# Delta-rule linear attention with short convolution and output gate, plus routed feed-forward

A Trainium2 kernel in raw Bass, and a series of changes to it. Each change is traced through the code, then its result is given.

The kernel normalises and projects the input, applies a short causal convolution with SiLU to queries, keys and values, and stores the results through staging tiles in `arena` to DRAM. A scan over `NSUP` = 32 super-chunks of `C` = 16 steps then loads two alternating slots of `KQf`, `KRf`, `BVf` and `Af` and works through `NB` = 4 blocks each: the tensor engine broadcasts key products from `PR` into PSUM, the vector engine advances `X`, and the scalar engine decays the state `S`. A last loop over `NCH` = 4 chunks centres and normalises each head, gates it, and projects it with `WO` before adding the base held in `BASEC`. The engines run separate instruction streams, ordered only by counting semaphores, and the phases reuse the same `arena` bytes.

## The inputs

The reference program's inputs, by name, type and shape:

~~~text
L0_attn_x: float32 [4, 512, 256]
L0_attn_Wq: float32 [2048, 256]
L0_attn_Wk: float32 [2048, 256]
L0_attn_Wv: float32 [2048, 256]
L0_attn_Wa: float32 [2048, 256]
L0_attn_ba: float32 [2048]
L0_attn_Wb: float32 [16, 256]
L0_attn_bb: float32 [16]
L0_attn_conv_q_w: float32 [2048, 1, 4]
L0_attn_conv_q_b: float32 [2048]
L0_attn_conv_k_w: float32 [2048, 1, 4]
L0_attn_conv_k_b: float32 [2048]
L0_attn_conv_v_w: float32 [2048, 1, 4]
L0_attn_conv_v_b: float32 [2048]
L0_attn_Wg: float32 [2048, 256]
L0_attn_ln_g: float32 [128]
L0_attn_ln_b: float32 [128]
L0_attn_Wo: float32 [256, 2048]
L0_ffn_W_router: float32 [256, 8]
L0_ffn_W_gate: float32 [256, 688]
L0_ffn_W_up: float32 [256, 688]
L0_ffn_W_down: float32 [688, 256]
L0_ffn_sA_gate: float32 [256, 8]
L0_ffn_sB_gate: float32 [8, 688]
L0_ffn_sA_up: float32 [256, 8]
L0_ffn_sB_up: float32 [8, 688]
L0_ffn_sA_down: float32 [688, 8]
L0_ffn_sB_down: float32 [8, 256]
L0_ffn_A_gate: float32 [8, 256, 8]
L0_ffn_B_gate: float32 [8, 8, 688]
L0_ffn_A_up: float32 [8, 256, 8]
L0_ffn_B_up: float32 [8, 8, 688]
L0_ffn_A_down: float32 [8, 688, 8]
L0_ffn_B_down: float32 [8, 8, 256]
L0_ffn_expert_bias: float32 [8]
~~~

## The kernel

This version passes the check below. Parts that the changes do not touch are left out, as marked.

~~~python
from contextlib import ExitStack
import concourse.bass as bass
from concourse import mybir
F32 = mybir.dt.float32
ALU = mybir.AluOpType
ACT = mybir.ActivationFunctionType
AX = mybir.AxisListType
B, T, D, H, DH = 4, 512, 256, 16, 128
NP = B * H
NT = B * T
KC = 4
E, R, DFF = 8, 8, 688
C = 16
BL = 4
NB = C // BL
NSUP = T // C
HALO = (KC - 1) * B
NI = 2 * C
LR = E * R + R
NF = (DFF + 127) // 128
FW = (DFF + NF - 1) // NF
FT = [min(FW, DFF - FW * f) for f in range(NF)]
NX = NT // 128
CH = 512
NCH = NT // CH
OFF = [0, 7, 12, 15]
K_SCALE = float(DH) ** -0.5
HALF = NP // 2
PC = 256
NPC = NT // PC
PT_ = PC // B
PSC = PT_ // C
OSC = CH // B // C
# ... lines 34 to 40 left out
NSMALL = WR0 + 2 * E
PIECES = []
# ... lines 43 to 45 left out
    PIECES.append([(half, a, b) for half in range(2) for a, b in cuts])
NPIECE = [len(x) for x in PIECES]
NXP = 4
NWK = 2 * sum(NPIECE) + 1 + NXP
WK0 = [2 * sum(NPIECE[:m]) for m in range(NB)]
NR = 16
SLOTS = [list(range(0, 5)), list(range(5, 10)), list(range(10, 14)), list(range(14, 18))]
ADD_AT = [[(0, 0), (1, 0), (1, 1), (2, 1), (3, 2)], [(0, 1), (1, 1), (2, 0), (2, 1), (3, 2)],
          [(0, 1), (1, 1), (2, 1), (3, 2)], [(0, 1), (1, 1), (2, 1), (3, 2)]]
NQ = 3 * H // 4
JOBS, FIRST, EXTRA = [], [], []
# ... lines 57 to 62 left out
NJ = len(JOBS)
WSLOT = {"q": 0, "k": 1, "v": 2, "a": 3}
TAPS = KC - 1
def build(nc, x_tm, wqT, wkT, wvT, waT, wgT, woT, small, w_gate, w_up, w_down, a_gate, b_gate,
          a_up, b_up, a_down, b_down, out):
    def dram(name, shape):
        return nc.dram_tensor(name, shape, F32, kind="Internal").ap()
# ... lines 70 to 75 left out
    with ExitStack() as ctx:
        def sb(name, shape):
            return ctx.enter_context(nc.sbuf_tensor(name, shape, F32))
        def sem(name):
            return ctx.enter_context(nc.semaphore(name))
        XNT = sb("XNT", [128, 2, HALO + NT])
        SM = sb("SM", [128, NSMALL])
# ... lines 83 to 89 left out
        NARENA = 48256
        arena = sb("arena", [128, NARENA])
        CW = SM[:, CW0:CW0 + 3 * KC * H].rearrange("p (x i h) -> p x i h", x=3, i=KC)
        CB = SM[:, CB0:CB0 + 3 * H].rearrange("p (x h) -> p x h", x=3)
        BA = SM[:, BA0:BA0 + H]
        BB = SM[:, BB0:BB0 + H]
        LNG, LNB = SM[:, LN0:LN0 + 1], SM[:, LN0 + 1:LN0 + 2]
        WB = SM[:, WB0:WB0 + 2 * H].rearrange("p (c h) -> p c h", c=2)
        EB = SM[:, EB0:EB0 + E]
        WR = SM[:, WR0:WR0 + 2 * E].rearrange("p (c e) -> p c e", c=2)
        pos = [0]
        def take(n):
            pos[0] += n
            assert pos[0] <= NARENA
            return arena[:, pos[0] - n:pos[0]]
        W4 = take(4 * 2 * H * DH).rearrange("p (x c n) -> p x c n", x=4, c=2)
        after_w4 = pos[0]
        KQST = take(PSC * NI * NP)
        KRST = take(PSC * C * NP)
        BVST = take(PSC * C * NP)
        AST = take(PSC * C * NP)
        BETA = take(PSC * C * NP)
        PRE = take(2 * 4 * (HALO + PC)).rearrange("p (s h n) -> p s h n", s=2, h=4)
        ACC = take(3 * 4 * PC).rearrange("p (s h n) -> p s h n", s=3, h=4)
        SIG = take(2 * 4 * PC).rearrange("p (s h n) -> p s h n", s=2, h=4)
        def by_head(tile, h, nh=1, te=1, e=0):
            v = tile.rearrange("p (t e g b h) -> p e g h t b", e=te, g=2, b=B, h=8)[:, e, h // 8]
            return v[:, h % 8:h % 8 + nh]
        pos[0] = 0
        S = take(NP * DH).rearrange("v (p k) -> v p k", p=NP)
        Sr = S.rearrange("v (u a r e) k -> v u r a e k", u=4, a=2, r=4)
        Xf = [take(NI * NP)]
        PTZ = take(4 * 8 * DH).rearrange("r (g s v) -> r g s v", g=4, s=8)
# ... lines 123 to 132 left out
        STR = take(2 * 4 * DH).rearrange("k (s a e v) -> k s a e v", s=2, a=2, e=2)
        Xf.append(take(NI * NP))
        KTBf.insert(0, take(2048))
        X = [x.rearrange("v (i p) -> v i p", p=NP) for x in Xf]
        KTB = [x.rearrange("r (s e k) -> r s e k", s=8, e=2) for x in KTBf]
        KQ = [x.rearrange("k (i p) -> k i p", p=NP) for x in KQf]
        KR = [x.rearrange("k (a t p) -> k a t p", a=2, p=HALF) for x in KRf]
        BV = [x.rearrange("v (t p) -> v t p", p=NP) for x in BVf]
        A = [x.rearrange("v (t p) -> v t p", p=NP) for x in Af]
        W = take(C * NP).rearrange("v (a t p) -> v a t p", a=2, p=HALF)
        PR = take(16 * NP).rearrange("k (i p) -> k i p", p=NP)
        GBD = take(2 * 24 * HALF).rearrange("r (a i p) -> r a i p", a=2, i=24)
        G2 = take(8 * NI * 2).rearrange("r (s i e) -> r s i e", s=8, e=2)
        take(8 * NI * 6)
        PPf = take(C * NP)
        PP = PPf.rearrange("v (p t) -> v p t", t=C)
        WHT = PPf[:, 0:256]
        TT = PPf[:, 256:256 + 7 * NP].rearrange("v (a i p) -> v a i p", a=2, i=7)
        KP = take(C * NP).rearrange("k (p t) -> k p t", t=C)
        PTf = take(8 * DH)
        PT = PTf.rearrange("r (s v) -> r s v", s=8)
        OT = take(C * NP)
        SFX = [take(NB * 3 * NP).rearrange("v (m j p) -> v m j p", m=NB, j=3) for _ in range(2)]
        ABL = [take(NB * NP).rearrange("v (m p) -> v m p", m=NB) for _ in range(2)]
        ASF = [take(NB * NP).rearrange("v (m p) -> v m p", m=NB) for _ in range(2)]
        ACH = [take(NP) for _ in range(2)]
        WGT = take(2 * H * DH).rearrange("p (c n) -> p c n", c=2)
        wgt_at = pos[0] - 2 * H * DH
        pos[0] = 0
        WO = take(H * D).rearrange("p (h d) -> p h d", h=H)
        OC = take(OSC * C * NP)
        GATE = take(H * CH).rearrange("p (h n) -> p h n", h=H)
        BASEC = take(4 * D).rearrange("p (q d) -> p q d", q=4)
        SQO = take(2 * CH).rearrange("p (s n) -> p s n", s=2)
        STD = take(2 * CH).rearrange("p (s n) -> p s n", s=2)
        RSTD = take(2 * CH).rearrange("p (s n) -> p s n", s=2)
        NRM = take(2 * CH).rearrange("p (s n) -> p s n", s=2)
        AFF = take(2 * CH).rearrange("p (s n) -> p s n", s=2)
        Z = take(2 * CH).rearrange("p (s n) -> p s n", s=2)
        YT = take(2 * CH).rearrange("p (c n) -> p c n", c=2)
# ... lines 173 to 175 left out
        XIN = take(NX * D).rearrange("p (n d) -> p n d", n=NX)
        XNf = take(NX * D)
        XN = XNf.rearrange("p (n d) -> p n d", n=NX)
        GT = XNf[:, 0:NX * 64].rearrange("p (n a b) -> p n a b", n=NX, a=E)
        EQ = XNf[:, 1024:1024 + NX * 64].rearrange("p (n a b) -> p n a b", n=NX, a=E)
        WEXP = XNf[:, 2048:2048 + NX * LR].rearrange("p (n l) -> p n l", n=NX)
        HID = XNf[:, 0:NF * CH].rearrange("p (f t) -> p f t", f=NF)
        WG = take(2 * DFF).rearrange("p (c f) -> p c f", c=2)
        WU = take(2 * DFF).rearrange("p (c f) -> p c f", c=2)
        WD = take(NF * D).rearrange("p (f d) -> p f d", f=NF)
        BG = take(DFF)
        BU = take(DFF)
        AD = take(NF * LR).rearrange("p (f l) -> p f l", f=NF)
        AG = take(2 * LR).rearrange("p (c l) -> p c l", c=2)
        AU = take(2 * LR).rearrange("p (c l) -> p c l", c=2)
        BD = take(D)
        WT = take(NT)
        XAG = take(CH)
        XAU = take(CH)
        SG = take(2 * CH).rearrange("p (s t) -> p s t", s=2)
        SQ = SG.rearrange("p s t -> p (s t)")
        HAD = take(CH)
        BASE = take(2 * D).rearrange("p (s d) -> p s d", s=2)
        ST8 = take(8 * NX).rearrange("p (k n) -> p k n", k=8)
        SC = take(NX * E).rearrange("p (n e) -> p n e", n=NX)
        BI = take(NX * E).rearrange("p (n e) -> p n e", n=NX)
        RK = take(NX * E).rearrange("p (n e) -> p n e", n=NX)
        tri = take(E * E).rearrange("p (e f) -> p e f", e=E)
        PS = ctx.enter_context(nc.psum_tensor("PS", [128, 8 * 512], F32))
        def bank(i, n=512, k=1):
            return PS[:, 512 * i:512 * i + n * k]
# ... lines 207 to 233 left out
        o_ready, o_stored = sem("o_ready"), sem("o_stored")
        ld_last, ld_wo, oc_in, centre_ready = sem("ld_last"), sem("ld_wo"), sem("oc_in"), sem("centre_ready")
        gate_psum, gate_raw, gate_ready, base_in = sem("gate_psum"), sem("gate_raw"), sem("gate_ready"), sem("base_in")
        cen_psum, squared, var_psum, std = sem("cen_psum"), sem("squared"), sem("var_psum"), sem("std")
        rstd, normed, affine, gated = sem("rstd"), sem("normed"), sem("affine"), sem("gated")
        y_step, y_ready, yt_psum, fin, out_stored = sem("y_step"), sem("y_ready"), sem("yt_psum"), sem("out_tile"), sem("out_stored")
        block = ctx.enter_context(nc.Block())
        x_v = x_tm.rearrange("(n p) d -> p n d", p=128)
        @block.sync
        def _(sp):
# ... lines 244 to 266 left out
            def store_chunk(c, which):
                for dst, tile, staged, count, stored in (
                        (kq_d, KQST, silu_done, c * NQ + 2 * NQ // 3 + 3, kq_stored),
                        (kr_d, KRST, kr_staged, c * (NQ // 3) + NQ // 3, kr_stored),
                        (bv_d, BVST, silu_done, c * NQ + NQ + 3, bv_stored),
                        (a_d, AST, job_free, c * NJ + NJ + 8, a_stored))[which]:
                    sp.wait_ge(staged, count)
                    sp.dma_start(dst[bass.ds(c * PSC, PSC)].rearrange("s k x -> k s x"),
                                 tile.rearrange("k (s x) -> k s x", s=PSC)).then_inc(stored, 16)
# ... lines 276 to 278 left out
            def load(n, c):
                for dst, src in ((KQf, kq_d), (KRf, kr_d), (BVf, bv_d), (Af, a_d)):
                    s = src[n] if isinstance(n, int) else src[bass.ds(n, 1)].rearrange("s k x -> k (s x)")
                    sp.dma_start(dst[c], s).then_inc(in_ready[c], 16)
            def store_outputs(n):
                sp.wait_ge(o_ready, n + 2)
                sp.dma_start(o_d[bass.ds(n, 1)].rearrange("s v x -> v (s x)"), OT).then_inc(o_stored, 16)
# ... lines 286 to 313 left out
            with sp.Fori(0, NCH - 1) as c:
                sp.wait_ge(cen_psum, c * H + H)
                sp.dma_start(OC.rearrange("v (s x) -> v s x", s=OSC), o_d[bass.ds(c * OSC + OSC, OSC)].rearrange("s v x -> v s x")).then_inc(oc_in, 16)
                for q in range(4):
                    sp.wait_ge(fin, c * 4 + q + 2)
                    sp.dma_start(out[bass.ds(c * CH + 128 * q, 128), :], BASEC[:, q, :]).then_inc(out_stored, 16)
                sp.wait_ge(out_stored, c * 64 + 64)
                sp.dma_start(BASEC[:, :, :], base_d[bass.ds(c * CH + CH, CH), :].rearrange("(q p) d -> p q d", p=128)).then_inc(base_in, 16)
            for q in range(4):
                sp.wait_ge(fin, (NCH - 1) * 4 + q + 2)
                sp.dma_start(out[(NCH - 1) * CH + 128 * q:(NCH - 1) * CH + 128 * (q + 1), :], BASEC[:, q, :]).then_inc(out_stored, 16)
            sp.wait_ge(out_stored, NCH * 64)
        @block.gpsimd
        def _(pool):
            pool.dma_start(SM[:, :], small).then_inc(ld_small, 16)
            nc.gpsimd.memset(ident[:, :], 0.0).then_inc(consts, 1)
            nc.gpsimd.memset(tri[:, :, :], 1.0).then_inc(consts, 1)
            nc.gpsimd.memset(ones[:, :], 1.0).then_inc(consts, 1)
            nc.gpsimd.memset(eps[:, :], 1e-5).then_inc(consts, 1)
            nc.gpsimd.memset(XNT[:, :, 0:HALO], 0.0).then_inc(consts, 1)
            pool.wait_ge(consts, 5)
            nc.gpsimd.affine_select(out=ident[:, :], in_=ident[:, :], compare_op=ALU.not_equal, fill=1.0,
                                    base=0, pattern=[[-1, 128]], channel_multiplier=1).then_inc(consts, 1)
            nc.gpsimd.affine_select(out=tri[:, :, :], in_=tri[:, :, :], compare_op=ALU.is_gt, fill=0.0,
                                    base=0, pattern=[[1, E], [-1, E]], channel_multiplier=0).then_inc(consts, 1)
            pool.wait_ge(job_full, NPC * NJ)
            nc.gpsimd.memset(S[:, :, :], 0.0).then_inc(zeros, 1)
        @block.scalar
        def _(act):
            act.wait_ge(consts, 4)
            for c in range(4):
                act.wait_ge(ln_var, c + 1)
                nc.scalar.activation(ST8[:, 2, 4 * c:4 * c + 4], ST8[:, 1, 4 * c:4 * c + 4], ACT.Sqrt,
                                     bias=eps[:, 0:1], scale=1.0 / D).then_inc(ln_std, 1)
                if c > 0:
                    for k in range(2):
                        act.wait_ge(xnT_psum, 2 * (c - 1) + k + 1)
                        nc.scalar.copy(XNT[:, k, HALO + CH * (c - 1):HALO + CH * c], bank(2 * (c - 1) + k)).then_inc(xnT_ready, 1)
            for k in range(2):
                act.wait_ge(xnT_psum, 6 + k + 1)
                nc.scalar.copy(XNT[:, k, HALO + CH * 3:HALO + CH * 4], bank(6 + k)).then_inc(xnT_ready, 1)
            act.wait_ge(logits, 1)
            nc.scalar.activation(SC[:, :, :], bank(0, 128).rearrange("p (n e) -> p n e", n=NX), ACT.Sigmoid).then_inc(scores, 1)
            for i in range(4):
                act.wait_ge(wT_psum, i + 1)
                nc.scalar.copy(WT[0:LR, CH * i:CH * (i + 1)], bank(1 + i)[0:LR, :]).then_inc(wT_ready, 1)
            with act.Fori(0, NCH) as c:
                for f in range(NF):
# ... lines 362 to 386 left out
                def sigmoid(x):
                    act.wait_ge(tap_add, (c * NQ + x + 1) * (4 * TAPS))
                    nc.scalar.activation(SIG[:, x % 2], ACC[:, x % 3], ACT.Sigmoid).then_inc(sig_ready, 1)
                def stage_keys(x):
                    act.wait_ge(k_scaled, c * (NQ // 3) + x - NQ // 3 + 1)
                    if x == NQ // 3:
                        act.wait_ge(kr_stored, c * 16 + 16)
                    for h in range(4):
                        hh = 4 * (x - NQ // 3) + h
                        ins = nc.scalar.copy(KRST.rearrange("k (s g t b h) -> k g h s t b", s=PSC, g=2, b=B, h=8)[:, hh // 8, hh % 8],
                                             ACC[:, x % 3, h, :].rearrange("k (s t b) -> k s t b", s=PSC, b=B))
                    ins.then_inc(kr_staged, 1)
# ... lines 399 to 419 left out
            with act.Fori(0, NSUP // 2) as i:
                for c in range(2):
# ... lines 422 to 438 left out
                    def decay(k):
                        if k < NR:
                            u, r = divmod(k, 4)
                            act.wait_ge(s_updated, n * NR + k + 1)
                            for a in range(2):
                                for e in range(2):
                                    p = 16 * u + 8 * a + 2 * r + e
                                    ins = nc.scalar.mul(S[:, p, :], S[:, p, :], ACH[c][:, p:p + 1])
                            ins.then_inc(s_scaled, 1)
# ... lines 448 to 463 left out
                    for k in range(2):
                        act.wait_ge(pt_psum, n * 2 + k + 1)
                        nc.scalar.copy(PT[:, 4 * k:4 * k + 4, :], bank(7 * k).rearrange("r (s v) -> r s v", s=4)).then_inc(pt_ready, 1)
                    act.wait_ge(pt_ready, n * 2 + 2)
                    for k in range(2):
                        for g in range(4):
                            nc.scalar.mul(PTZ[:, g, 4 * k:4 * k + 4, :], PT[:, 4 * k:4 * k + 4, :], mask4[:, g:g + 1]).then_inc(ptz_ready, 1)
                    act.wait_ge(x_step, n * C + C)
                    act.wait_ge(o_stored, n * 16 + 16)
                    nc.scalar.copy(OT.rearrange("v (t p) -> v t p", p=NP), X[c].rearrange("v (t e) p -> v e t p", e=2)[:, 1]).then_inc(o_ready, 1)
            act.wait_ge(o_stored, 16 * NSUP + 16)
            for h in range(H):
                act.wait_ge(gate_psum, h + 1)
                nc.scalar.copy(GATE[:, h, :], bank(h % 4)).then_inc(gate_raw, 1)
            def gate_sigmoid(q, count):
                act.wait_ge(gate_raw, count)
                g = GATE[:, 4 * q:4 * q + 4, :]
                nc.scalar.activation(g, g, ACT.Sigmoid).then_inc(gate_ready, 1)
            def project_out(c, more):
                for h in range(H + 4 if more else H + 2):
                    if h < H:
                        act.wait_ge(cen_psum, c * H + h + 1)
                        nc.scalar.activation(SQO[:, h % 2, :], bank(h % 3), ACT.Square).then_inc(squared, 1)
                    if 0 <= h - 1 < H:
                        act.wait_ge(var_psum, c * H + h)
                        nc.scalar.activation(STD[:, (h - 1) % 2, :], bank(4 + (h - 1) % 2), ACT.Sqrt, bias=eps[:, 0:1], scale=1.0 / DH).then_inc(std, 1)
                    if 0 <= h - 2 < H:
                        act.wait_ge(normed, c * H + h - 1)
                        nc.scalar.activation(AFF[:, h % 2, :], NRM[:, h % 2, :], ACT.Identity, bias=LNB, scale=LNG).then_inc(affine, 1)
                    if more and 0 <= h - 4:
                        j = h - 4
                        act.wait_ge(gate_psum, (c + 1) * H + j + 1)
                        act.wait_ge(gated, c * H + j + 1)
                        nc.scalar.copy(GATE[:, j, :], bank(3)).then_inc(gate_raw, 1)
                        if h >= H + 2:
                            q = h - H - 2
                            gate_sigmoid(q, (c + 1) * H + 4 * q + 4)
                act.wait_ge(y_step, c * H + H)
                for dh in range(2):
                    nc.scalar.copy(YT[:, dh, :], bank(6 + dh)).then_inc(y_ready, 1)
                if more:
                    for q in range(2, 4):
                        gate_sigmoid(q, (c + 1) * H + 4 * q + 4)
# ... lines 507 to 512 left out
        def _(dve):
# ... lines 514 to 538 left out
            def link(ins):
                ins.then_inc(rt_step, 1)
                steps[0] += 1
                dve.wait_ge(rt_step, steps[0])
# ... lines 543 to 583 left out
            with dve.Fori(0, NPC) as c:
                def conv(x):
                    kind = JOBS[FIRST[x]][0]
                    w = "qkv".index(kind)
                    dve.wait_ge(job_free, c * NJ + 8 + FIRST[x] + 4)
                    for i in range(TAPS):
                        for h in range(4):
                            hh = 4 * (x % (NQ // 3)) + h
                            if i > 0:
                                dve.wait_ge(tap_add, (c * NQ + x) * (4 * TAPS) + 4 * (i - 1) + h + 1)
                            acc = ACC[:, x % 3, h, :]
                            nc.vector.scalar_tensor_tensor(acc, PRE[:, x % 2, h, B * i:B * i + PC], CW[:, w, i, hh:hh + 1], acc, ALU.mult, ALU.add).then_inc(tap_add, 1)
                def finish(x):
# ... lines 597 to 608 left out
                    else:
                        tt(acc, acc, sig, ALU.mult).then_inc(v_silu, 1)
                        dve.wait_ge(v_silu, c * (NQ // 3) + x - 2 * NQ // 3 + 1)
                        if x == 2 * NQ // 3:
                            dve.wait_ge(bv_stored, c * 16 + 16)
                        tt(by_head(BVST, h0, 4), acc_t, by_head(BETA, h0, 4), ALU.mult).then_inc(silu_done, 1)
                for x in range(NQ):
# ... lines 616 to 619 left out
            def decays(base, c):
                A4 = Af[c].rearrange("v (m j p) -> v m j p", m=NB, j=BL)
                nc.vector.tensor_copy(SFX[c][:, :, 2, :], A4[:, :, 3, :]).then_inc(sfx, 1)
                tt(SFX[c][:, :, 1, :], A4[:, :, 2, :], A4[:, :, 3, :], ALU.mult).then_inc(sfx, 1)
                dve.wait_ge(sfx, base + 2)
                tt(SFX[c][:, :, 0, :], A4[:, :, 1, :], SFX[c][:, :, 1, :], ALU.mult).then_inc(sfx, 1)
                dve.wait_ge(sfx, base + 3)
                tt(ABL[c], A4[:, :, 0, :], SFX[c][:, :, 0, :], ALU.mult).then_inc(sfx, 1)
                dve.wait_ge(sfx, base + 4)
                nc.vector.tensor_copy(ASF[c][:, 2, :], ABL[c][:, 3, :]).then_inc(sfx, 1)
                tt(ASF[c][:, 1, :], ABL[c][:, 2, :], ABL[c][:, 3, :], ALU.mult).then_inc(sfx, 1)
                dve.wait_ge(sfx, base + 6)
                tt(ASF[c][:, 0, :], ABL[c][:, 1, :], ASF[c][:, 1, :], ALU.mult).then_inc(sfx, 1)
                dve.wait_ge(sfx, base + 7)
                tt(ACH[c], ABL[c][:, 0, :], ASF[c][:, 0, :], ALU.mult).then_inc(sfx, 1)
            def prods(m, j, c):
                t = BL * m + j
                e, hi = 2 * t + 1, 2 * BL * (m + 1)
                tt(PR[:, OFF[j]:OFF[j] + hi - e, :].rearrange("k i (a p) -> k a i p", a=2), KQ[c][:, e:hi, :].rearrange("k i (a p) -> k a i p", a=2),
                   KR[c][:, :, t, :].unsqueeze(2).to_broadcast([128, 2, hi - e, HALF]), ALU.mult).then_inc(prod_ready, 1)
            dve.wait_ge(job_full, NPC * NJ)
            for tile in (PTZ[:, :, :, :], KTBf[1], Xf[0]):
                nc.vector.memset(tile, 0.0).then_inc(zeros, 1)
            dve.wait_ge(bv_stored, 16 * NPC + 16)
            dve.wait_ge(a_stored, 16 * NPC + 16)
            dve.wait_ge(in_ready[0], 64)
            for c in range(2):
                nc.vector.memset(ASF[c][:, NB - 1, :], 1.0).then_inc(zeros, 1)
            dve.wait_ge(zeros, 6)
            decays(0, 0)
            for j in range(BL):
                prods(0, j, 0)
            with dve.Fori(0, NSUP // 2) as i:
                for c in range(2):
                    n = i * 2 + c
# ... lines 655 to 657 left out
                    def mask_piece(m, u):
                        if m < NB - 1:
                            half, a, b = PIECES[m][u]
                            k = WK0[m] + u
                            dve.wait_ge(wk_full, wk + k + 1)
                            tt(GBD[:, half, a - 8:b - 8, :], bank(3 + k % 2)[:, 0:HALF * (b - a)].rearrange("r (i p) -> r i p", p=HALF),
                               maskG[:, :].unsqueeze(1).to_broadcast([128, b - a, HALF]), ALU.mult).then_inc(wk_free, 1)
                        else:
                            k = WK0[m] + u
                            dve.wait_ge(wk_full, wk + k + 1)
                            tt(G2.rearrange("r s i e -> r (s i) e"), bank(3 + k % 2).rearrange("r (x e) -> r x e", e=2),
                               maskKT[:, :].unsqueeze(1).to_broadcast([128, 8 * NI, 2]), ALU.mult).then_inc(wk_free, 1)
                    def add_updates(m, at):
                        for k, x in zip(SLOTS[m], ADD_AT[m]):
                            if x == at and k < NR:
                                u, r = divmod(k, 4)
                                dve.wait_ge(up_psum, n * NR + k + 1)
                                sv = Sr[:, u, r].rearrange("v a e k -> v a (e k)")
                                tt(sv, sv, bank(7).rearrange("v (a x) -> v a x", a=2), ALU.add).then_inc(s_updated, 1)
                    for m in range(NB):
                        hi = 2 * BL * (m + 1)
                        for j in range(BL):
# ... lines 680 to 682 left out
                                dve.wait_ge(x_step, n * C + t)
                            tt(W[:, :, t, :], BV[c][:, t, :].rearrange("v (a p) -> v a p", a=2), Xc[:, 2 * t, :].rearrange("v (a p) -> v a p", a=2), ALU.subtract).then_inc(w_ready, 1)
                            tt(Xc[:, e:hi, :], Xc[:, e:hi, :], A[c][:, t, :].unsqueeze(1).to_broadcast([128, hi - e, NP]), ALU.mult).then_inc(x_decayed, 1)
                            for u in range(NPIECE[m] if m < NB - 1 else 1):
                                if (min(u + 1, BL - 1) if m > 0 else u) == j:
                                    mask_piece(m, u)
                            add_updates(m, (j, 0))
                            if j == 0:
                                dve.wait_ge(bcast_psum, n * 8 + 2 * m + 2)
                            dve.wait_ge(w_ready, n * C + t + 1)
                            g = PS[:, 512:1536].rearrange("v (a i p) -> v a i p", a=2, p=HALF)[:, :, OFF[j]:OFF[j] + hi - e, :]
                            wb = W[:, :, t, :].unsqueeze(2).to_broadcast([128, 2, hi - e, HALF])
                            tt(TT[:, :, 0:hi - e, :], g, wb, ALU.mult).then_inc(wg_ready, 1)
                            if m < NB - 1:
                                prods(m + 1, j, c)
                            else:
                                if j == 0:
                                    dve.wait_ge(in_ready[d], (i + 1 + c) * 64)
                                prods(0, j, d)
                            dve.wait_ge(wg_ready, n * C + t + 1)
                            dve.wait_ge(x_decayed, n * C + t + 1)
                            xs = Xc[:, e:hi, :].rearrange("v i (a p) -> v a i p", a=2)
                            tt(xs, xs, TT[:, :, 0:hi - e, :], ALU.add).then_inc(x_step, 1)
                            add_updates(m, (j, 1))
                        wl = W[:, :, BL * m:BL * m + 3, :]
                        tt(wl, wl, SFX[c][:, m, :, :].rearrange("v j (a p) -> v a j p", a=2), ALU.mult).then_inc(what_ready, 1)
                        if m < NB - 1:
                            tt(Xc[:, hi:NI, :], Xc[:, hi:NI, :], ABL[c][:, m, :].unsqueeze(1).to_broadcast([128, NI - hi, NP]), ALU.mult).then_inc(x_blk, 1)
                            add_updates(m, (BL - 1, 2))
                            dve.wait_ge(x_blk, n * 3 + m + 1)
                            for u, (half, a, b) in enumerate(PIECES[m]):
                                k = WK0[m] + NPIECE[m] + u
                                dve.wait_ge(wk_full, wk + k + 1)
                                xs = Xc[:, a:b, HALF * half:HALF * (half + 1)]
                                tt(xs, xs, bank(3 + k % 2)[:, 0:HALF * (b - a)].rearrange("v (i p) -> v i p", p=HALF), ALU.add).then_inc(wk_free, 1)
                            dve.wait_ge(wk_free, wk + WK0[m + 1])
                    dve.wait_ge(what_ready, n * NB + NB)
                    for a in range(2):
                        ps = slice(HALF * a, HALF * (a + 1))
                        tt(PP[:, ps, :].rearrange("v p (m j) -> v m j p", j=BL), W[:, a, :, :].rearrange("v (m j) p -> v m j p", j=BL),
                           ASF[c][:, :, ps].unsqueeze(2).to_broadcast([128, NB, BL, HALF]), ALU.mult).then_inc(p_ready, 1)
                    decays(n * 8 + 8, d)
                    dve.wait_ge(x_ready, n * NR + NR)
                    for g in range(4):
                        dve.wait_ge(wk_full, wk + WK0[NB - 1] + 1 + g + 1)
                        xs = X[d].rearrange("v i (s g e) -> v g s i e", s=8, g=4)[:, g]
                        tt(xs, xs, bank(3 + g).rearrange("v (s i e) -> v s i e", s=8, e=2), ALU.add).then_inc(wk_free, 1)
                    dve.wait_ge(wk_free, wk + NWK)
            nc.vector.nop().then_inc(fin, 1)
            dve.wait_ge(oc_in, 16)
            nc.vector.tensor_scalar(centre, ident[:, :], -1.0 / DH, None, ALU.add).then_inc(centre_ready, 1)
            with dve.Fori(0, NCH) as c:
                for h in range(H + 1):
                    if h < H:
                        dve.wait_ge(std, c * H + h + 1)
                        nc.vector.reciprocal(RSTD[:, h % 2, :], STD[:, h % 2, :]).then_inc(rstd, 1)
                        dve.wait_ge(rstd, c * H + h + 1)
                        tt(NRM[:, h % 2, :], bank(h % 3), RSTD[:, h % 2, :], ALU.mult).then_inc(normed, 1)
                    if h > 0:
                        j = h - 1
                        dve.wait_ge(affine, c * H + j + 1)
                        if j % 4 == 0:
                            dve.wait_ge(gate_ready, c * 4 + j // 4 + 1)
                        if j >= 2:
                            dve.wait_ge(y_step, c * H + j - 1)
                        tt(Z[:, j % 2, :], AFF[:, j % 2, :], GATE[:, j, :], ALU.mult).then_inc(gated, 1)
                dve.wait_ge(base_in, c * 16 + 16)
                for q in range(4):
                    dve.wait_ge(yt_psum, c * 4 + 2 * (q // 2) + 2)
                    tt(BASEC[:, q, :], bank(4 + q // 2)[:, D * (q % 2):D * (q % 2 + 1)], BASEC[:, q, :], ALU.add).then_inc(fin, 1)
        @block.tensor
        def _(pe):
# ... lines 755 to 821 left out
            def broadcast_products(prod_count):
                pe.wait_ge(prod_ready, prod_count)
                for a in range(2):
                    mm(bank(1 + a).rearrange("v (i p) -> v i p", p=HALF), ones[:, :], PR[:, :, HALF * a:HALF * (a + 1)], start=True, stop=True).then_inc(bcast_psum, 1)
            def key_products(m, u, c):
                half, a, b = PIECES[m][u]
                k = WK0[m] + u
                mm(bank(3 + k % 2)[:, 0:HALF * (b - a)].rearrange("r (i p) -> r i p", p=HALF), KR[c][:, half, BL * m:BL * (m + 1), :].rearrange("k t p -> k (t p)"),
                   KQ[c][:, a:b, HALF * half:HALF * (half + 1)], start=True, stop=True).then_inc(wk_full, 1)
# ... lines 831 to 835 left out
            with pe.Fori(0, NSUP // 2) as i:
                for c in range(2):
# ... lines 838 to 840 left out
                    def update(k):
                        if k < NR:
                            u, r = divmod(k, 4)
                            if k > 0:
                                pe.wait_ge(s_updated, n * NR + k)
                            if u % 2 == 0:
                                pe.wait_ge(ptz_ready, n * 8 + 4 * (u // 2) + r + 1)
                            for a in range(2):
                                s = 2 * u + a
                                ins = mm(bank(7)[:, 256 * a:256 * (a + 1)], PTZ[:, r, s, :], KTB[d][:, s].rearrange("r e k -> r (e k)"), start=True, stop=True)
                            ins.then_inc(up_psum, 1)
                    def read(k):
# ... lines 853 to 868 left out
                        if 0 <= j < NR:
                            u, r = divmod(j, 4)
                            pe.wait_ge(s_scaled, n * NR + j + 1)
                            if j > 0:
                                pe.wait_ge(st_ready, n * NR + j)
                            for a in range(2):
                                for e in range(2):
# ... lines 876 to 878 left out
                    def products(m, u):
                        k = WK0[m] + u
                        pe.wait_ge(wk_free, wk + k - 1)
                        if m < NB - 1:
                            key_products(m, u, c)
                        else:
                            for s in range(8):
                                for g in range(4):
                                    p0 = 8 * s + 2 * g
                                    ins = mm(bank(3 + k % 2)[32 * g:32 * g + 32, 64 * s:64 * s + 64].rearrange("r (i e) -> r i e", e=2),
                                             KP[:, p0:p0 + 2, :].rearrange("k p t -> k (p t)"), KQ[d][:, :, p0:p0 + 2], start=True, stop=True)
                            ins.then_inc(wk_full, 1)
                    for m in range(NB):
                        np_ = NPIECE[m] if m < NB - 1 else 1
                        for x, k in enumerate(SLOTS[m]):
                            update(k)
                            if m < NB - 1 and k == SLOTS[m][-1]:
                                if m > 0:
                                    pe.wait_ge(kt_ready, n * 2 + m)
                                pe.wait_ge(what_ready, n * NB + m + 1)
                                for a in range(2):
                                    ins = nc.tensor.transpose(bank(0)[:, 128 * a:128 * (a + 1)], W[:, a, BL * m:BL * (m + 1), :].rearrange("v t p -> v (t p)"), ident[:, :])
# ... lines 901 to 905 left out
                        if m < NB - 1:
                            pe.wait_ge(wht_ready, n * 3 + m + 1)
                            for u, (half, a, b) in enumerate(PIECES[m]):
                                k = WK0[m] + NPIECE[m] + u
                                pe.wait_ge(wk_free, wk + k - 1)
                                mm(bank(3 + k % 2)[:, 0:HALF * (b - a)].rearrange("r (i p) -> r i p", p=HALF), WHT[:, 128 * half:128 * (half + 1)], GBD[:, half, a - 8:b - 8, :],
                                   start=True, stop=True).then_inc(wk_full, 1)
                            pe.wait_ge(wg_ready, n * C + BL * (m + 1))
                            broadcast_products(n * C + BL * (m + 2))
                            if m < 2:
                                pe.wait_ge(kp_ready, n + 1)
                                for s in range(4):
                                    ins = nc.tensor.transpose(bank(0)[:, 128 * s:128 * (s + 1)], KP[:, 8 * (4 * m + s):8 * (4 * m + s) + 8, :].rearrange("k q t -> k (q t)"), ident[:, :])
                                ins.then_inc(kt_psum, 1)
                            for u in range(2 if m < NB - 2 else 1):
                                products(m + 1, u)
                        else:
                            pe.wait_ge(wg_ready, n * C + C)
                            broadcast_products(n * C + C + BL)
                            pe.wait_ge(s_updated, n * NR + NR)
                            pe.wait_ge(p_ready, n * 2 + 2)
                            for s in range(8):
                                ins = nc.tensor.transpose(bank(7 * (s // 4))[:, 128 * (s % 4):128 * (s % 4 + 1)], PP[:, 8 * s:8 * s + 8, :].rearrange("v q t -> v (q t)"), ident[:, :])
                                if s % 4 == 3:
                                    ins.then_inc(pt_psum, 1)
                            pe.wait_ge(pt_ready, n * 2 + 2)
                            pe.wait_ge(wk_free, wk + WK0[m] + 1)
                            pe.wait_ge(x_ready, n * NR + NR)
                            for s in range(8):
                                for g in range(4):
                                    rows = slice(32 * g, 32 * g + 32)
                                    ins = mm(bank(3 + g)[:, 64 * s:64 * s + 64], PT[rows, s, :], G2[rows, s].rearrange("r i e -> r (i e)"), start=True, stop=True)
                                    if s == 7:
                                        ins.then_inc(wk_full, 1)
                            for u in range(2):
                                pe.wait_ge(wk_free, wk + NWK - NXP + u + 1)
                                key_products(0, u, d)
            pe.wait_ge(ld_last, 16)
            pe.wait_ge(wk_free, NWK * NSUP)
            pe.wait_ge(pt_ready, 2 * NSUP)
            def gate(h, xs, b):
                for kt in range(2):
                    ins = mm(bank(b), WGT[:, kt, DH * h:DH * (h + 1)], xs[kt], start=(kt == 0), stop=(kt == 1))
                ins.then_inc(gate_psum, 1)
            def project_out(c, more):
                for h in range(H + 4 if more else H + 3):
                    if h < H:
                        if h == 0:
                            pe.wait_ge(gate_raw, c * H + H)
                            pe.wait_ge(oc_in, c * 16 + 16)
                        if h >= 3:
                            pe.wait_ge(normed, c * H + h - 2)
                        mm(bank(h % 3).rearrange("v (t b) -> v t b", b=B), centre,
                           OC.rearrange("v (t g b h) -> v g h t b", g=2, b=B, h=8)[:, h // 8, h % 8], start=True, stop=True).then_inc(cen_psum, 1)
                    j = h - 1
                    if 0 <= j < H:
                        if j == 0:
                            pe.wait_ge(fin, c * 4 + 1)
                        if j >= 2:
                            pe.wait_ge(std, c * H + j - 1)
                        pe.wait_ge(squared, c * H + j + 1)
                        mm(bank(4 + j % 2), ones[:, :], SQO[:, j % 2, :], start=True, stop=True).then_inc(var_psum, 1)
                    j = h - 3
                    if 0 <= j < H:
                        pe.wait_ge(gated, c * H + j + 1)
                        for dh in range(2):
                            ins = mm(bank(6 + dh), WO[:, j, 128 * dh:128 * (dh + 1)], Z[:, j % 2, :], start=(j == 0), stop=(j == H - 1))
                        ins.then_inc(y_step, 1)
                    j = h - 4
                    if more and j >= 0:
                        pe.wait_ge(gate_raw, (c + 1) * H + j)
                        gate(j, [XNT[:, kt, bass.ds(c * CH + HALO + CH, CH)] for kt in range(2)], 3)
                pe.wait_ge(y_ready, c * 2 + 2)
                for q in range(4):
                    for dh in range(2):
                        ins = nc.tensor.transpose(bank(4 + q // 2)[:, D * (q % 2) + 128 * dh:D * (q % 2) + 128 * (dh + 1)], YT[:, dh, 128 * q:128 * (q + 1)], ident[:, :])
                    ins.then_inc(yt_psum, 1)
# ... lines 983 to 991 left out
def kernel(**inputs):
# ... lines 993 to 996 left out
    def attn(k):
        return a["L0_attn_" + k]
    def ffn(k):
        return a["L0_ffn_" + k]
    def per_head(v):
        return np.moveaxis(v.reshape(H, DH, -1), 0, -1).reshape(DH, -1)
    def two_tiles(v):
        return v.reshape(2, 128, -1).transpose(1, 0, 2).reshape(128, -1)
    def rows(v):
        return np.broadcast_to(v[None, :], (128, v.shape[0]))
    def lora_a(experts, shared):
        return np.concatenate([experts.transpose(1, 0, 2).reshape(shared.shape[0], -1), shared], axis=1)
    def lora_b(experts, shared):
        return np.concatenate([experts.reshape(-1, shared.shape[1]), shared], axis=0)
# ... lines 1011 to 1026 left out
    args = [nc.dram_tensor(k, v.shape, mybir.dt.from_np(v.dtype), kind="ExternalInput").ap() for k, v in arrays.items()]
    args.append(nc.dram_tensor("out", (NT, D), F32, kind="ExternalOutput").ap())
# ... lines 1029 to 1033 left out
~~~

## The check

Each version is built for the chip and then run in the instruction-level simulator with its race detector on. The run must end, and the outputs must be finite and agree with the reference within bounds. A version can fail by a data race (a PSUM bank conflict among them), a semaphore race, a deadlock, NaN or inf, wrong values, a read of memory that it has not written, or a refusal by the build. The simulator fills memory that was never written with NaN and refuses most reads of bytes that still belong to an earlier tile.

## Change 1, to the kernel above

~~~diff
--- before.py
+++ after.py
@@ -338,6 +338,27 @@
                                     base=0, pattern=[[1, E], [-1, E]], channel_multiplier=0).then_inc(consts, 1)
             pool.wait_ge(job_full, NPC * NJ)
             nc.gpsimd.memset(S[:, :, :], 0.0).then_inc(zeros, 1)
+            def prods(m, j, c):
+                t = BL * m + j
+                e, hi = 2 * t + 1, 2 * BL * (m + 1)
+                nc.gpsimd.tensor_tensor(PR[:, OFF[j]:OFF[j] + hi - e, :].rearrange("k i (a p) -> k a i p", a=2), KQ[c][:, e:hi, :].rearrange("k i (a p) -> k a i p", a=2),
+                                        KR[c][:, :, t, :].unsqueeze(2).to_broadcast([128, 2, hi - e, HALF]), ALU.mult).then_inc(prod_ready, 1)
+            pool.wait_ge(in_ready[0], 64)
+            for j in range(BL):
+                prods(0, j, 0)
+            with pool.Fori(0, NSUP // 2) as i:
+                for c in range(2):
+                    n = i * 2 + c
+                    d = 1 - c
+                    for m in range(NB):
+                        pool.wait_ge(bcast_psum, n * 8 + 2 * m + 2)
+                        if m == NB - 1:
+                            pool.wait_ge(in_ready[d], (i + 1 + c) * 64)
+                        for j in range(BL):
+                            if m < NB - 1:
+                                prods(m + 1, j, c)
+                            else:
+                                prods(0, j, d)
         @block.scalar
         def _(act):
             act.wait_ge(consts, 4)
@@ -632,11 +653,6 @@
                 tt(ASF[c][:, 0, :], ABL[c][:, 1, :], ASF[c][:, 1, :], ALU.mult).then_inc(sfx, 1)
                 dve.wait_ge(sfx, base + 7)
                 tt(ACH[c], ABL[c][:, 0, :], ASF[c][:, 0, :], ALU.mult).then_inc(sfx, 1)
-            def prods(m, j, c):
-                t = BL * m + j
-                e, hi = 2 * t + 1, 2 * BL * (m + 1)
-                tt(PR[:, OFF[j]:OFF[j] + hi - e, :].rearrange("k i (a p) -> k a i p", a=2), KQ[c][:, e:hi, :].rearrange("k i (a p) -> k a i p", a=2),
-                   KR[c][:, :, t, :].unsqueeze(2).to_broadcast([128, 2, hi - e, HALF]), ALU.mult).then_inc(prod_ready, 1)
             dve.wait_ge(job_full, NPC * NJ)
             for tile in (PTZ[:, :, :, :], KTBf[1], Xf[0]):
                 nc.vector.memset(tile, 0.0).then_inc(zeros, 1)
@@ -647,8 +663,6 @@
                 nc.vector.memset(ASF[c][:, NB - 1, :], 1.0).then_inc(zeros, 1)
             dve.wait_ge(zeros, 6)
             decays(0, 0)
-            for j in range(BL):
-                prods(0, j, 0)
             with dve.Fori(0, NSUP // 2) as i:
                 for c in range(2):
                     n = i * 2 + c
@@ -693,12 +707,6 @@
                             g = PS[:, 512:1536].rearrange("v (a i p) -> v a i p", a=2, p=HALF)[:, :, OFF[j]:OFF[j] + hi - e, :]
                             wb = W[:, :, t, :].unsqueeze(2).to_broadcast([128, 2, hi - e, HALF])
                             tt(TT[:, :, 0:hi - e, :], g, wb, ALU.mult).then_inc(wg_ready, 1)
-                            if m < NB - 1:
-                                prods(m + 1, j, c)
-                            else:
-                                if j == 0:
-                                    dve.wait_ge(in_ready[d], (i + 1 + c) * 64)
-                                prods(0, j, d)
                             dve.wait_ge(wg_ready, n * C + t + 1)
                             dve.wait_ge(x_decayed, n * C + t + 1)
                             xs = Xc[:, e:hi, :].rearrange("v i (a p) -> v a i p", a=2)
~~~

The change moves `prods` from the vector engine to the gpsimd engine, which now paces itself by `in_ready` and `bcast_psum`. Two things are to be checked: whether each rewrite of `PR` follows the `broadcast_products` matmuls that read its previous contents, and whether the first gpsimd write of `PR` follows every access to the staging tiles that share its `arena` bytes.

Each `broadcast_products` issues two matmuls that read `PR` and increment `bcast_psum`, so four blocks add 8. Gpsimd refills `PR` only behind `pool.wait_ge(bcast_psum, n * 8 + 2 * m + 2)`, the count at which the vector engine takes block m's broadcast as done. Both readers of the old products have finished, so the rewrites are ordered.

`AST` follows `W4` (16384), `KQST` (8192), `KRST` and `BVST` (4096 each), so it starts at column 32768. In the scan layout the takes from `PR` through `WGT` total 15488, and the tiles ahead fill the other 32768 of `NARENA`. `PR` is therefore the first 1024 columns of `AST`. The store of `AST` adds 16 to `a_stored`, which holds 16 before the first; the eighth brings 144, the `16 * NPC + 16` for which the vector engine waits.

After `consts`, gpsimd waits only for `job_full` and `in_ready[0]` before its first product. The store waits for `job_free` instead, and `in_ready[0]` counts four loads into other tiles. The Trainium skill's DMA page says that completion is not FIFO per issuing engine. The first `prods(0, 0, 0)` writes into those columns unordered with the last store's read.

Verdict: it fails with a data race.

Result: the version failed with a data race.

~~~text
RaceCondition: Single-core race (core 0)
WRITE(arena) without proper synchronization with prior op READ(arena) that updates a_stored to 144, but this WRITE only waited on a_stored >= 128. The prior op is SDMA packets on HWDGE queue of SP (qSPDynamicHW) engines 0,1,2,3,4,5,6,7,8,9,10,11,12,13,14,15 (#69 on engine 0).
Prior Instruction I-177 :  SP DMACopy wait:S[job_free]>=520 out=[dt.float32@a_d_set+3670016:[[1024, 128], [131072, 4], [1, 1024]]] in=[dt.float32@arena_set+32768:[[48256, 128], [1024, 4], [1, 1024]]] queue=qSPDynamicHW mode=Copy oob_is_err=True cce_op=AluOpType.bypass single_packet=False ant_dge_precooked=True  update:S[a_stored]+=16
[cut]
~~~

## Change 2, to the kernel above

~~~diff
--- before.py
+++ after.py
@@ -142,8 +142,7 @@
         W = take(C * NP).rearrange("v (a t p) -> v a t p", a=2, p=HALF)
         PR = take(16 * NP).rearrange("k (i p) -> k i p", p=NP)
         GBD = take(2 * 24 * HALF).rearrange("r (a i p) -> r a i p", a=2, i=24)
-        G2 = take(8 * NI * 2).rearrange("r (s i e) -> r s i e", s=8, e=2)
-        take(8 * NI * 6)
+        G2 = take(8 * NI * 8).rearrange("r (s i p) -> r s i p", s=8, p=8)
         PPf = take(C * NP)
         PP = PPf.rearrange("v (p t) -> v p t", t=C)
         WHT = PPf[:, 0:256]
@@ -665,8 +664,8 @@
                         else:
                             k = WK0[m] + u
                             dve.wait_ge(wk_full, wk + k + 1)
-                            tt(G2.rearrange("r s i e -> r (s i) e"), bank(3 + k % 2).rearrange("r (x e) -> r x e", e=2),
-                               maskKT[:, :].unsqueeze(1).to_broadcast([128, 8 * NI, 2]), ALU.mult).then_inc(wk_free, 1)
+                            tt(G2[:, 2 * u:2 * u + 2].rearrange("r s i p -> r (s i) p"), bank(3 + k % 2).rearrange("r (x p) -> r x p", p=8),
+                               mask8[:, :].unsqueeze(1).to_broadcast([128, 2 * NI, 8]), ALU.mult).then_inc(wk_free, 1)
                     def add_updates(m, at):
                         for k, x in zip(SLOTS[m], ADD_AT[m]):
                             if x == at and k < NR:
@@ -683,7 +682,7 @@
                                 dve.wait_ge(x_step, n * C + t)
                             tt(W[:, :, t, :], BV[c][:, t, :].rearrange("v (a p) -> v a p", a=2), Xc[:, 2 * t, :].rearrange("v (a p) -> v a p", a=2), ALU.subtract).then_inc(w_ready, 1)
                             tt(Xc[:, e:hi, :], Xc[:, e:hi, :], A[c][:, t, :].unsqueeze(1).to_broadcast([128, hi - e, NP]), ALU.mult).then_inc(x_decayed, 1)
-                            for u in range(NPIECE[m] if m < NB - 1 else 1):
+                            for u in range(NPIECE[m] if m < NB - 1 else NXP):
                                 if (min(u + 1, BL - 1) if m > 0 else u) == j:
                                     mask_piece(m, u)
                             add_updates(m, (j, 0))
@@ -723,10 +722,11 @@
                            ASF[c][:, :, ps].unsqueeze(2).to_broadcast([128, NB, BL, HALF]), ALU.mult).then_inc(p_ready, 1)
                     decays(n * 8 + 8, d)
                     dve.wait_ge(x_ready, n * NR + NR)
-                    for g in range(4):
-                        dve.wait_ge(wk_full, wk + WK0[NB - 1] + 1 + g + 1)
-                        xs = X[d].rearrange("v i (s g e) -> v g s i e", s=8, g=4)[:, g]
-                        tt(xs, xs, bank(3 + g).rearrange("v (s i e) -> v s i e", s=8, e=2), ALU.add).then_inc(wk_free, 1)
+                    for u in range(NXP):
+                        k = WK0[NB - 1] + NXP + u
+                        dve.wait_ge(wk_full, wk + k + 1)
+                        xs = X[d][:, :, 16 * u:16 * u + 16].rearrange("v i (a p) -> v a i p", a=2)
+                        tt(xs, xs, bank(3 + u).rearrange("v (a i p) -> v a i p", a=2, p=8), ALU.add).then_inc(wk_free, 1)
                     dve.wait_ge(wk_free, wk + NWK)
             nc.vector.nop().then_inc(fin, 1)
             dve.wait_ge(oc_in, 16)
@@ -882,14 +882,13 @@
                         if m < NB - 1:
                             key_products(m, u, c)
                         else:
-                            for s in range(8):
-                                for g in range(4):
-                                    p0 = 8 * s + 2 * g
-                                    ins = mm(bank(3 + k % 2)[32 * g:32 * g + 32, 64 * s:64 * s + 64].rearrange("r (i e) -> r i e", e=2),
-                                             KP[:, p0:p0 + 2, :].rearrange("k p t -> k (p t)"), KQ[d][:, :, p0:p0 + 2], start=True, stop=True)
+                            for a in range(2):
+                                s = 2 * u + a
+                                ins = mm(bank(3 + k % 2)[:, 256 * a:256 * (a + 1)].rearrange("r (i p) -> r i p", p=8), KP[:, 8 * s:8 * s + 8, :].rearrange("k p t -> k (p t)"),
+                                         KQ[d][:, :, 8 * s:8 * s + 8], start=True, stop=True)
                             ins.then_inc(wk_full, 1)
                     for m in range(NB):
-                        np_ = NPIECE[m] if m < NB - 1 else 1
+                        np_ = NPIECE[m] if m < NB - 1 else NXP
                         for x, k in enumerate(SLOTS[m]):
                             update(k)
                             if m < NB - 1 and k == SLOTS[m][-1]:
@@ -917,7 +916,7 @@
                                 for s in range(4):
                                     ins = nc.tensor.transpose(bank(0)[:, 128 * s:128 * (s + 1)], KP[:, 8 * (4 * m + s):8 * (4 * m + s) + 8, :].rearrange("k q t -> k (q t)"), ident[:, :])
                                 ins.then_inc(kt_psum, 1)
-                            for u in range(2 if m < NB - 2 else 1):
+                            for u in range(2):
                                 products(m + 1, u)
                         else:
                             pe.wait_ge(wg_ready, n * C + C)
@@ -929,14 +928,16 @@
                                 if s % 4 == 3:
                                     ins.then_inc(pt_psum, 1)
                             pe.wait_ge(pt_ready, n * 2 + 2)
-                            pe.wait_ge(wk_free, wk + WK0[m] + 1)
-                            pe.wait_ge(x_ready, n * NR + NR)
-                            for s in range(8):
-                                for g in range(4):
-                                    rows = slice(32 * g, 32 * g + 32)
-                                    ins = mm(bank(3 + g)[:, 64 * s:64 * s + 64], PT[rows, s, :], G2[rows, s].rearrange("r i e -> r (i e)"), start=True, stop=True)
-                                    if s == 7:
-                                        ins.then_inc(wk_full, 1)
+                            for u in range(NXP):
+                                k = WK0[m] + NXP + u
+                                if u < 2:
+                                    pe.wait_ge(wk_free, wk + k - 1)
+                                elif u == 2:
+                                    pe.wait_ge(x_ready, n * NR + NR)
+                                for a in range(2):
+                                    s = 2 * u + a
+                                    ins = mm(bank(3 + u)[:, 256 * a:256 * (a + 1)], PT[:, s, :], G2[:, s].rearrange("r i p -> r (i p)"), start=True, stop=True)
+                                ins.then_inc(wk_full, 1)
                             for u in range(2):
                                 pe.wait_ge(wk_free, wk + NWK - NXP + u + 1)
                                 key_products(0, u, d)
~~~

The change replaces the 32-row pair products of the last block with full 128-row products over eight heads, processed in `NXP` pieces with a larger `G2`. Two things are to be checked: whether `NWK` and the offsets built on it match the `wk_full` and `wk_free` increments per super-chunk, and whether each of banks 3 to 6 is drained before a matmul overwrites it.

Let P be `2 * sum(NPIECE)`, the unchanged work of blocks 0 to 2. The last block now masks `NXP` = 4 products and then adds 4 products into `X[d]`, each with one `wk_full` and one `wk_free` increment: P + 8 per super-chunk. `NWK` is still `2 * sum(NPIECE) + 1 + NXP`, or P + 5. Counts built on `WK0` hold in super-chunk 0, while counts built on `NWK` are 3 short.

Final product u = 0 enters bank 3 after `wk_free` reaches P + 3, which covers `products(3, 2)`, that bank's previous user. Product u = 1 enters bank 4 after P + 4, and banks 5 and 6 follow `x_ready`. Next comes `pe.wait_ge(wk_free, wk + NWK - NXP + u + 1)`, which for super-chunk 0 and u = 0 is P + 2, already passed. The vector engine reaches P + 5 only by adding bank 3 into `X[d]`.

So `key_products(0, 0, d)`, with k = 0, writes bank 3 with nothing ordering it against that read. The Trainium skill's PSUM page calls two engines on one bank and quadrant at once a collision, and the pending product may be overwritten too.

Verdict: it fails with a data race.

Result: the version failed with a data race.

~~~text
PsumBankConflict: PSUM bank conflict (core 0): DVE READ(PS) and the earlier PE WRITE(PS) both use PSUM bank 3, partitions 0-31, and nothing orders them: the earlier instruction is PE instruction #1881 and engine DVE is only synchronized with PE instructions through #1874. Two engines may not access one 2048-byte PSUM bank within the same 32-partition quadrant at the same time, reads included and whether or not their bytes overlap (here partitions 0-127 on PE and 0-127 on DVE): the bank is one single-ported RAM per partition and the hardware does not arbitrate. On trn2 the NEFF runs to completion and NRT reports TRAINIUM_NC_ERROR_TYPE_PSUM_COLLISION (NRT_EXEC_COMPLETED_WITH_ERR, code 1004), a colliding read can return corrupted data and a colliding Activation or DVE write is mostly dropped; measured for every pairing of a PE write, an Activation read or write and a DVE read or write in one block, clean across quadrants and across banks. Order the two with a semaphore wait, or put them on different banks. (neuron-cc's scheduler fences such pairs, in a pass concourse does not run; Tile serializes the accesses to each PSUM bank.)
[cut]
~~~

## Change 3, to the kernel above

~~~diff
--- before.py
+++ after.py
@@ -164,7 +164,6 @@
         GATE = take(H * CH).rearrange("p (h n) -> p h n", h=H)
         BASEC = take(4 * D).rearrange("p (q d) -> p q d", q=4)
         SQO = take(2 * CH).rearrange("p (s n) -> p s n", s=2)
-        STD = take(2 * CH).rearrange("p (s n) -> p s n", s=2)
         RSTD = take(2 * CH).rearrange("p (s n) -> p s n", s=2)
         NRM = take(2 * CH).rearrange("p (s n) -> p s n", s=2)
         AFF = take(2 * CH).rearrange("p (s n) -> p s n", s=2)
@@ -234,7 +233,7 @@
         o_ready, o_stored = sem("o_ready"), sem("o_stored")
         ld_last, ld_wo, oc_in, centre_ready = sem("ld_last"), sem("ld_wo"), sem("oc_in"), sem("centre_ready")
         gate_psum, gate_raw, gate_ready, base_in = sem("gate_psum"), sem("gate_raw"), sem("gate_ready"), sem("base_in")
-        cen_psum, squared, var_psum, std = sem("cen_psum"), sem("squared"), sem("var_psum"), sem("std")
+        cen_psum, squared, var_psum = sem("cen_psum"), sem("squared"), sem("var_psum")
         rstd, normed, affine, gated = sem("rstd"), sem("normed"), sem("affine"), sem("gated")
         y_step, y_ready, yt_psum, fin, out_stored = sem("y_step"), sem("y_ready"), sem("yt_psum"), sem("out_tile"), sem("out_stored")
         block = ctx.enter_context(nc.Block())
@@ -485,11 +484,11 @@
                         act.wait_ge(cen_psum, c * H + h + 1)
                         nc.scalar.activation(SQO[:, h % 2, :], bank(h % 3), ACT.Square).then_inc(squared, 1)
                     if 0 <= h - 1 < H:
-                        act.wait_ge(var_psum, c * H + h)
-                        nc.scalar.activation(STD[:, (h - 1) % 2, :], bank(4 + (h - 1) % 2), ACT.Sqrt, bias=eps[:, 0:1], scale=1.0 / DH).then_inc(std, 1)
-                    if 0 <= h - 2 < H:
-                        act.wait_ge(normed, c * H + h - 1)
-                        nc.scalar.activation(AFF[:, h % 2, :], NRM[:, h % 2, :], ACT.Identity, bias=LNB, scale=LNG).then_inc(affine, 1)
+                        j = h - 1
+                        act.wait_ge(var_psum, c * H + j + 1)
+                        if j >= 2:
+                            act.wait_ge(normed, c * H + j - 1)
+                        nc.scalar.activation(RSTD[:, j % 2, :], bank(4 + j % 2), ACT.Abs_reciprocal_sqrt, bias=eps[:, 0:1], scale=1.0 / DH).then_inc(rstd, 1)
                     if more and 0 <= h - 4:
                         j = h - 4
                         act.wait_ge(gate_psum, (c + 1) * H + j + 1)
@@ -732,14 +731,20 @@
             dve.wait_ge(oc_in, 16)
             nc.vector.tensor_scalar(centre, ident[:, :], -1.0 / DH, None, ALU.add).then_inc(centre_ready, 1)
             with dve.Fori(0, NCH) as c:
-                for h in range(H + 1):
+                for h in range(H + 2):
                     if h < H:
-                        dve.wait_ge(std, c * H + h + 1)
-                        nc.vector.reciprocal(RSTD[:, h % 2, :], STD[:, h % 2, :]).then_inc(rstd, 1)
                         dve.wait_ge(rstd, c * H + h + 1)
+                        if h >= 2:
+                            dve.wait_ge(affine, c * H + h - 1)
                         tt(NRM[:, h % 2, :], bank(h % 3), RSTD[:, h % 2, :], ALU.mult).then_inc(normed, 1)
-                    if h > 0:
+                    if 0 <= h - 1 < H:
                         j = h - 1
+                        dve.wait_ge(normed, c * H + j + 1)
+                        if j >= 2:
+                            dve.wait_ge(gated, c * H + j - 1)
+                        nc.vector.tensor_scalar(AFF[:, j % 2, :], NRM[:, j % 2, :], LNG, LNB, ALU.mult, ALU.add).then_inc(affine, 1)
+                    if 0 <= h - 2 < H:
+                        j = h - 2
                         dve.wait_ge(affine, c * H + j + 1)
                         if j % 4 == 0:
                             dve.wait_ge(gate_ready, c * 4 + j // 4 + 1)
@@ -948,7 +953,7 @@
                     ins = mm(bank(b), WGT[:, kt, DH * h:DH * (h + 1)], xs[kt], start=(kt == 0), stop=(kt == 1))
                 ins.then_inc(gate_psum, 1)
             def project_out(c, more):
-                for h in range(H + 4 if more else H + 3):
+                for h in range(H + 4):
                     if h < H:
                         if h == 0:
                             pe.wait_ge(gate_raw, c * H + H)
@@ -962,16 +967,15 @@
                         if j == 0:
                             pe.wait_ge(fin, c * 4 + 1)
                         if j >= 2:
-                            pe.wait_ge(std, c * H + j - 1)
+                            pe.wait_ge(rstd, c * H + j - 1)
                         pe.wait_ge(squared, c * H + j + 1)
                         mm(bank(4 + j % 2), ones[:, :], SQO[:, j % 2, :], start=True, stop=True).then_inc(var_psum, 1)
-                    j = h - 3
+                    j = h - 4
                     if 0 <= j < H:
                         pe.wait_ge(gated, c * H + j + 1)
                         for dh in range(2):
                             ins = mm(bank(6 + dh), WO[:, j, 128 * dh:128 * (dh + 1)], Z[:, j % 2, :], start=(j == 0), stop=(j == H - 1))
                         ins.then_inc(y_step, 1)
-                    j = h - 4
                     if more and j >= 0:
                         pe.wait_ge(gate_raw, (c + 1) * H + j)
                         gate(j, [XNT[:, kt, bass.ds(c * CH + HALO + CH, CH)] for kt in range(2)], 3)
~~~

The change computes `RSTD` in one scalar activation, moves the affine step to the vector engine, and runs the `WO` matmuls one head later. Two things are to be checked: whether each slot of `RSTD`, `NRM`, `AFF` and `Z` is rewritten only after its last reader finishes, and whether the waits among the scalar, vector and tensor loops can always be met.

For j >= 2 the scalar engine rewrites `RSTD[:, j % 2, :]` after `normed` reaches c * H + j - 1, which includes the read for head j - 2. `NRM` waits for `affine`, `AFF` for `gated` and `Z` for `y_step`, each at the count of the slot's reader two heads back. Heads 0 and 1 of the next chunk need no such wait: the scalar engine has passed `y_step` at c * H + H, the vector engine has passed `yt_psum` behind it, and head 15's `WO` matmuls need its `gated`, hence its `affine` and `normed`.

Tensor iteration h issues the centring of head h, the variance of h - 1 and `WO` of h - 4. It asks for `normed` and `rstd` of h - 3, `squared` of h - 1 and `gated` of h - 4, which vector iteration h - 2 supplies. Vector iteration h needs `rstd` of h, from tensor iteration h + 1, and `y_step` of h - 4, from tensor iteration h; neither waits for vector iteration h. The gate copy of h - 4 needs `gated` of h - 4 and `gate_psum` of h - 4, from tensor iteration h. With `range(H + 4)` in every chunk, h = 19 issues `WO` of head 15, so all 16 `y_step` increments arrive.

Verdict: it passes the check.

Result: the version passed the check.

## Change 4, to the kernel above

~~~diff
--- before.py
+++ after.py
@@ -338,6 +338,29 @@
                                     base=0, pattern=[[1, E], [-1, E]], channel_multiplier=0).then_inc(consts, 1)
             pool.wait_ge(job_full, NPC * NJ)
             nc.gpsimd.memset(S[:, :, :], 0.0).then_inc(zeros, 1)
+            def prods(m, j, c):
+                t = BL * m + j
+                e, hi = 2 * t + 1, 2 * BL * (m + 1)
+                nc.gpsimd.tensor_tensor(PR[:, OFF[j]:OFF[j] + hi - e, :].rearrange("k i (a p) -> k a i p", a=2), KQ[c][:, e:hi, :].rearrange("k i (a p) -> k a i p", a=2),
+                                        KR[c][:, :, t, :].unsqueeze(2).to_broadcast([128, 2, hi - e, HALF]), ALU.mult).then_inc(prod_ready, 1)
+            pool.wait_ge(bv_stored, 16 * NPC + 16)
+            pool.wait_ge(a_stored, 16 * NPC + 16)
+            pool.wait_ge(in_ready[0], 64)
+            for j in range(BL):
+                prods(0, j, 0)
+            with pool.Fori(0, NSUP // 2) as i:
+                for c in range(2):
+                    n = i * 2 + c
+                    d = 1 - c
+                    for m in range(NB):
+                        pool.wait_ge(bcast_psum, n * 8 + 2 * m + 2)
+                        if m == NB - 1:
+                            pool.wait_ge(in_ready[d], (i + 1 + c) * 64)
+                        for j in range(BL):
+                            if m < NB - 1:
+                                prods(m + 1, j, c)
+                            else:
+                                prods(0, j, d)
         @block.scalar
         def _(act):
             act.wait_ge(consts, 4)
@@ -632,11 +655,6 @@
                 tt(ASF[c][:, 0, :], ABL[c][:, 1, :], ASF[c][:, 1, :], ALU.mult).then_inc(sfx, 1)
                 dve.wait_ge(sfx, base + 7)
                 tt(ACH[c], ABL[c][:, 0, :], ASF[c][:, 0, :], ALU.mult).then_inc(sfx, 1)
-            def prods(m, j, c):
-                t = BL * m + j
-                e, hi = 2 * t + 1, 2 * BL * (m + 1)
-                tt(PR[:, OFF[j]:OFF[j] + hi - e, :].rearrange("k i (a p) -> k a i p", a=2), KQ[c][:, e:hi, :].rearrange("k i (a p) -> k a i p", a=2),
-                   KR[c][:, :, t, :].unsqueeze(2).to_broadcast([128, 2, hi - e, HALF]), ALU.mult).then_inc(prod_ready, 1)
             dve.wait_ge(job_full, NPC * NJ)
             for tile in (PTZ[:, :, :, :], KTBf[1], Xf[0]):
                 nc.vector.memset(tile, 0.0).then_inc(zeros, 1)
@@ -647,8 +665,6 @@
                 nc.vector.memset(ASF[c][:, NB - 1, :], 1.0).then_inc(zeros, 1)
             dve.wait_ge(zeros, 6)
             decays(0, 0)
-            for j in range(BL):
-                prods(0, j, 0)
             with dve.Fori(0, NSUP // 2) as i:
                 for c in range(2):
                     n = i * 2 + c
@@ -693,12 +709,6 @@
                             g = PS[:, 512:1536].rearrange("v (a i p) -> v a i p", a=2, p=HALF)[:, :, OFF[j]:OFF[j] + hi - e, :]
                             wb = W[:, :, t, :].unsqueeze(2).to_broadcast([128, 2, hi - e, HALF])
                             tt(TT[:, :, 0:hi - e, :], g, wb, ALU.mult).then_inc(wg_ready, 1)
-                            if m < NB - 1:
-                                prods(m + 1, j, c)
-                            else:
-                                if j == 0:
-                                    dve.wait_ge(in_ready[d], (i + 1 + c) * 64)
-                                prods(0, j, d)
                             dve.wait_ge(wg_ready, n * C + t + 1)
                             dve.wait_ge(x_decayed, n * C + t + 1)
                             xs = Xc[:, e:hi, :].rearrange("v i (a p) -> v a i p", a=2)
~~~

The change moves `prods` from the vector engine to gpsimd, behind waits on `bv_stored`, `a_stored`, `in_ready` and `bcast_psum`. Two things are to be checked: whether loads into `KQf` and `KRf` wait until the gpsimd reads of them finish, and whether every gpsimd write of `PR` follows the last use of the bytes it replaces, by `broadcast_products` or by the staging tiles.

`load` issues its DMAs into `KQf`, `KRf`, `BVf` and `Af` with no wait between them, so what orders `BVf[c]` after its last reader orders all four. That reader is the vector subtraction at t = 15, behind `bcast_psum` at n * 8 + 8. The broadcast giving that count waits for `prod_ready` at n * 16 + 16, all sixteen gpsimd products of super-chunk n. Their reads of slot c are finished.

`PR` lies on the first 1024 columns of `AST`, from 32768. Gpsimd first waits for `a_stored` at `16 * NPC + 16` = 144, so all eight stores have read `AST`. Each refill waits for `bcast_psum` at n * 8 + 2 * m + 2, after both matmuls that read the old products.

The removed vector wait on `in_ready[d]` also preceded `decays(n * 8 + 8, d)`, which reads `Af[d]`. `mask_piece(3, 0)` still waits for `products(3, 0)`, which reads `KQ[d]` and is issued at the end of tensor block 2, independent of that wait. The four loads share `in_ready[d]`, so a matmul ordered after `KQf[d]` is ordered after `Af[d]`.

Verdict: it passes the check.

Result: the version passed the check.
